# A change to a kernel

A Trainium2 kernel in raw Bass. Each change is traced through the code before it is run; then its result is given, and at the end why.

## The inputs

From the reference program:

~~~python
kernel_name = 'mk_seq_postln_d1_jaxref_r4_a786d5'
_drawn_inputs = setup_inputs
def setup_inputs(seed: int=0):
    np.random.seed(seed)
    _w = jnp.asarray
    def _L0_attn_setup():
        import jax, jax.numpy as jnp
        import numpy as np
        B, N, E, H = (2, 512, 256, 16)
        D = E // H
        LN_EPS = 1e-05
        key = jax.random.key(seed)
        k1, k2 = jax.random.split(key)
        x = jax.random.normal(k1, (B, N, E), dtype=jnp.float32)
        gamma = jnp.ones((E,), dtype=jnp.float32)
        beta = jnp.zeros((E,), dtype=jnp.float32)
        w_qkv = jax.random.normal(k2, (3 * E, E), dtype=jnp.float32) * E ** (-0.5)
        return {'x': x, 'gamma': gamma, 'beta': beta, 'w_qkv': w_qkv}
    _L0_attn_in = _L0_attn_setup()
    def _L0_ffn_setup():
        import jax, jax.numpy as jnp
        import numpy as np
        D_IN, D_HID = (256, 1024)
        def _ternary(key, shape):
            return jax.random.randint(key, shape, -1, 2).astype(jnp.float32)
        def _tlin(x, w, s):
            return jnp.einsum('bsi,oi->bso', x, w) * s
        key = jax.random.key(seed)
        ks = jax.random.split(key, 12)
        inv = lambda fan: 1.0 / np.sqrt(fan).astype(np.float32)
        return {'x': jax.random.normal(ks[0], (4, 512, D_IN), dtype=jnp.float32), 'w1_w': _ternary(ks[1], (D_HID, D_IN)), 'w1_s': jax.random.uniform(ks[2], (D_HID,), dtype=jnp.float32) * inv(D_IN), 'w2_w': _ternary(ks[3], (D_HID, D_IN)), 'w2_s': jax.random.uniform(ks[4], (D_HID,), dtype=jnp.float32) * inv(D_IN), 'h1_w': _ternary(ks[5], (D_HID, D_HID)), 'h1_s': jax.random.uniform(ks[6], (D_HID,), dtype=jnp.float32) * inv(D_HID), 'h2_w': _ternary(ks[7], (D_HID, D_HID)), 'h2_s': jax.random.uniform(ks[8], (D_HID,), dtype=jnp.float32) * inv(D_HID), 'w3_w': _ternary(ks[9], (D_IN, D_HID)), 'w3_s': jax.random.uniform(ks[10], (D_IN,), dtype=jnp.float32) * inv(D_HID)}
    _L0_ffn_in = _L0_ffn_setup()
    _d = {'L0_attn_x': _L0_attn_in['x'], 'L0_attn_gamma': _L0_attn_in['gamma'], 'L0_attn_beta': _L0_attn_in['beta'], 'L0_attn_w_qkv': _L0_attn_in['w_qkv'], 'L0_ffn_w1_w': _L0_ffn_in['w1_w'], 'L0_ffn_w1_s': _L0_ffn_in['w1_s'], 'L0_ffn_w2_w': _L0_ffn_in['w2_w'], 'L0_ffn_w2_s': _L0_ffn_in['w2_s'], 'L0_ffn_h1_w': _L0_ffn_in['h1_w'], 'L0_ffn_h1_s': _L0_ffn_in['h1_s'], 'L0_ffn_h2_w': _L0_ffn_in['h2_w'], 'L0_ffn_h2_s': _L0_ffn_in['h2_s'], 'L0_ffn_w3_w': _L0_ffn_in['w3_w'], 'L0_ffn_w3_s': _L0_ffn_in['w3_s']}
    _x0 = _d['L0_attn_x']
    _d['L0_attn_x'] = jax.random.normal(jax.random.fold_in(jax.random.key(seed), 1), (1, 4096, 256), dtype=_x0.dtype)
    del _x0
    return _d
def setup_inputs(seed=0):
    import zlib
    import numpy as np
    out = dict(_drawn_inputs(seed))
    spreads = {'L0_attn_gamma': (1.0, 0.2), 'L0_attn_beta': (0.0, 0.1)}
    factors = {'L0_ffn_w1_w': 8.0,
     'L0_ffn_w1_s': 8.0,
     'L0_ffn_w2_w': 8.0,
     'L0_ffn_w2_s': 8.0,
     'L0_ffn_h1_w': 8.0,
     'L0_ffn_h1_s': 8.0,
     'L0_ffn_h2_w': 8.0,
     'L0_ffn_h2_s': 8.0,
     'L0_ffn_w3_w': 8.0,
     'L0_ffn_w3_s': 8.0}
    for name, (base, spread) in spreads.items():
        noise = np.random.default_rng([zlib.crc32(name.encode()), seed]).standard_normal(out[name].shape)
        drawn = base * np.exp(spread * noise) if base else spread * noise
        out[name] = jnp.asarray(drawn.astype(out[name].dtype))
    for name, factor in factors.items():
        out[name] = (out[name] * factor).astype(out[name].dtype)
    return out
~~~

## The kernel

This version passes the check below. Parts that the changes do not touch are left out, as marked.

~~~python
import math
import concourse.bass as bass
from concourse import mybir
from contextlib import ExitStack
fp32 = mybir.dt.float32
fp32r = mybir.dt.float32r
int32 = mybir.dt.int32
ALU = mybir.AluOpType
ACT = mybir.ActivationFunctionType
AX = mybir.AxisListType
S, E, H, FF = 4096, 256, 16, 1024
D = E // H
P = 128
EC, FC = E // P, FF // P
QB = 512
NJ = S // QB
TI = QB // P
G, GH = 4, 4
GE = GH * D
NB = G * NJ
# ... lines 21 to 26 left out
VW = D + 1
# ... lines 28 to 32 left out
NX = 6
NPB = 3
NRING = 7
# ... lines 36 to 42 stand in the diff
FIRST = 4
BLOCK = 32
# ... lines 45 to 51 stand in the diff
def steps_of(B):
    return TI * (B % NJ + 1) - 1
START = [sum(steps_of(b) for b in range(B)) for B in range(NB + 1)]
# ... lines 55 to 64 left out
def maxima_of(B):
    if B < INTRO_QK:
# ... lines 67 to 70 left out
class Schedule:
    def __init__(self):
        self.items = [(B, n) for B in range(NB) for n in range(len(maxima_of(B)))]
        self.index = {item: at for at, item in enumerate(self.items)}
# ... lines 75 to 81 stand in the diff
            while s > 0 and ahead < STACK_AHEAD:
                s -= 1
                ahead += sum(self.cost(*item) for item in per_step[s])
            s = max(s, START[B - NQ + 1] if B >= NQ else 0)
            assert s < first
            if B < NJ:
                for stage, lead in (("scale", SCALE_LEAD), ("norm", NORM_LEAD)):
                    after.setdefault(max(0, s - lead), []).append((stage, B))
            after.setdefault(s, []).append(("qk", B))
        for B in range(1, NB):
# ... lines 92 to 102 stand in the diff
            for item in per_step[s]:
                units.append(("unit",) + item)
                if item[1] == len(maxima_of(item[0])) - 1:
                    units.append(("rowmax", item[0]))
            half = (len(units) + 1) // 2
            self.ops += units[:half]
            self.ops += after.get(s, [])
            if s > 0 and t == 0:
# ... lines 111 to 121 stand in the diff
        self.count()
    def issue_order(self):
        step, found = 0, []
        for op in self.ops:
            if op[0] == "score":
                step = op[1]
            if op[0] in ISSUED:
                found.append((step + ISSUED[op[0]], op))
        self.issues = [op for _, op in sorted(found, key=lambda f: f[0])]
    def relays(self):
        self.relay, after = {}, False
        for op in self.ops:
            if op[0] == "score" or op[0] in COPIED:
                after = False
            if op[0] == "av":
                after = True
            if op[0] == "unit" and after:
                after = False
# ... lines 140 to 149 left out
        return (1, 0) if (B, n) in self.relay else (0, 1)
    def take_banks(self):
        now, act, dve, ended = 0.0, 0.0, 0.0, {}
        back, holder = [0.0] * NRING, [None] * NRING
# ... lines 154 to 160 stand in the diff
            return n
        def by_scalar(n, ready, length):
            nonlocal act
            act = max(act, ready) + length
            back[n] = act + 180
        for op in self.ops:
# ... lines 167 to 206 left out
    def intro(self):
        ops = self.ops
        first = [("unit", 0, n) for n in range(len(maxima_of(0)))]
        second = [("unit", 1, n) for n in range(INTRO_UNITS)]
        half = len(first) // 2
# ... lines 212 to 217 left out
    def spread(self):
# ... lines 219 to 226 left out
        for s in range(len(STEPS)):
# ... lines 228 to 235 left out
            while at < len(queue) and done + costs[at] / 2 <= goal + 1e-9:
                items.append(queue[at])
                done += costs[at]
                at += 1
            if s in due:
                while done < due[s] - 1e-9:
                    items.append(queue[at])
                    done += costs[at]
                    at += 1
            out.append(items)
        assert at == len(queue)
# ... lines 247 to 254 stand in the diff
def block_kernel(nc, x, gamma, beta, wqk, wv, w1, s1, w2, s2, h1w, h1s, h2w, h2s, w3, s3, out):
    with ExitStack() as ctx:
        def sb(name, shape, dt=fp32):
            return ctx.enter_context(nc.sbuf_tensor(name, shape, dt))
        xres = sb("xres", [P, S // P, E])
        ident = sb("ident", [P, P])
# ... lines 261 to 273 left out
        banks = [ctx.enter_context(nc.psum_tensor(f"bank{i}", [P, 512], fp32)) for i in range(8)]
# ... lines 275 to 289 left out
def attend(nc, x, gamma, beta, wqk, wv, xres, ident, eps, KB, QX, banks, ff_weights, low_bits, early, x1T, x1_mean,
           x1_rstd, ff_scales, scales, w3_scale, first_done):
    with ExitStack() as ctx:
        def sem(name):
            return ctx.enter_context(nc.semaphore(name))
        def sb(name, shape, dt=fp32):
            return ctx.enter_context(nc.sbuf_tensor(name, shape, dt))
# ... lines 297 to 302 left out
        V = sb("V", [P, NV * TI, VH, VW])
        PR = sb("PR", [P, NPB, GH, QB])
        wg = sb("wg", [P, 2, EC, 2 * GE])
        wvg = sb("wvg", [P, G // 2, EC, 2 * GE])
# ... lines 307 to 309 left out
        acc_sb = sb("acc_sb", [P, QB])
        mx_sb = sb("mx_sb", [P, NRB, QB])
        pm = sb("pm", [P, 2, TI, 2, 2, NJ])
        rowmax = sb("rowmax", [P, NX, TI, 2, 2])
# ... lines 314 to 321 stand in the diff
        sign = sb("sign", [P, 2])
        table = sb("table", [P, 1])
        picked = sb("picked", [P, 2])
# ... lines 325 to 333 left out
        direct_buffers = ((qk_hi, qk_sb), (qk_lo, acc_sb))
# ... lines 335 to 337 left out
        ACC = banks[NRING]
# ... lines 339 to 349 left out
        direct_done = sem("direct_done")
# ... lines 351 to 374 left out
        mrow_done = sem("mrow_done")
        st_ready = sem("st_ready")
        exp_done = sem("exp_done")
# ... lines 378 to 385 stand in the diff
        first_chunk = sem("first_chunk")
        x1_stat = sem("x1_stat")
        x1_root = sem("x1_root")
# ... lines 389 to 408 left out
        def ring_bank(*use):
            return banks[PLAN.bank[use]]
        def st_count(s, h):
            return GH * s + h + 1
        def mx_count(B, n, a):
            return PLAN.mx[B, n, a]
        def qk_count(B):
            return B - INTRO_QK + 1
        def stack_count(B):
# ... lines 418 to 423 stand in the diff
        CUTS = [0]
        for B, t in STEPS:
            CUTS.append(CUTS[-1] + (t >= TI * (B % NJ)))
# ... lines 427 to 434 left out
        def _(sp):
            def stack(B):
                if B >= NQ:
                    sp.wait_ge(st_ready, st_count(START[B - NQ + 1] - 1, GH - 1))
                if B >= NK:
                    last = B - NK - (B - NK) % NJ + NJ - 1
                    t = min(TI * ((B - NK) % NJ) + TI, steps_of(last)) - 1
                    sp.wait_ge(st_ready, st_count(START[last] + t, GH - 1))
# ... lines 443 to 448 left out
            def fill(B, a, part, q_rows, k_rows, done):
                for to, at, stacked_rows in ((q_slot(B), 0, q_rows), (k_slot(B), GE, k_rows)):
                    for r in stacked_rows:
                        lo = HALF * a + D * r
                        sp.dma_start(to[lo:lo + D, :, :].rearrange("d p q -> d (p q)").bitcast(fp32),
                                     part[at + 2 * D * a:at + 2 * D * (a + 1), :].bitcast(fp32)).then_inc(done, 16)
# ... lines 455 to 473 left out
            def turn_max(B):
                sp.wait_ge(mx_turned, B + 1)
                if B >= NM:
                    sp.wait_ge(st_ready, st_count(START[B - NM + 1] - 1, GH - 1))
                for a in range(2):
                    for b in range(P // BLOCK):
# ... lines 480 to 486 stand in the diff
                    stack(op[1])
                    if op[1] % NJ == 0 and op[1] < NB - NJ:
                        load_weights(op[1] // NJ + 1)
# ... lines 490 to 493 left out
            sp.dma_start(w3_scale[:, :], ff_scales[4].rearrange("(o e) -> o e", o=1).broadcast_to([P, E]))\
              .then_inc(scale_load, 16)
            for n, chunk in enumerate(weight_chunks()):
# ... lines 497 to 499 left out
                if n >= 3:
                    sp.wait_ge(or_done, n - 2)
                sp.dma_start(chunks[n % 2], chunk).then_inc(chunk_load[n % 2], 16)
            sp.wait_ge(or_done, n_chunks + 2)
            sp.dma_start(low_row[:, :], low_part[:, :]).then_inc(row_load, 16)
            sp.wait_ge(scale_load, 16 * 5)
            sp.wait_ge(hi_stacked, stack_count(NB - 1))
            sp.wait_ge(lo_stacked, stack_count(NB - 1))
            for g in range(2, G):
                sp.wait_ge(wg_load[g], 16)
        @block.gpsimd
        def _(pool):
            pool.memset(ident[:, :], 0.0).then_inc(zeroed, 1)
            pool.memset(below[:, :], 0.0).then_inc(zeroed, 1)
            pool.memset(qscale[:, :], float(D) ** -0.5).then_inc(zeroed, 1)
            pool.memset(eps[:, :], EPS).then_inc(consts, 1)
            pool.wait_ge(zeroed, 3)
            pool.affine_select(out=ident[:, :], in_=ident[:, :], compare_op=ALU.not_equal, fill=1.0, base=0,
# ... lines 518 to 522 left out
            pool.memset(V[:, :, :, D:VW], 1.0).then_inc(consts, 1)
# ... lines 524 to 531 left out
            def normalise(c):
                pool.wait_ge(rstd_done, 3)
                pool.wait_ge(xnt_ready, EC * c)
                for i in range(TI):
                    pool.tensor_scalar(xn_of(c)[:, i, :], xres[:, TI * c + i, :], mv[:, c, i, 0:1],
                                       rstd[:, c, i, :], ALU.subtract, ALU.mult).then_inc(xn_done, 1)
            def direct(B, k):
# ... lines 539 to 543 left out
                pool.tensor_tensor(slot[:, p, :], whole[:, :], hi[:, :].bitcast(fp32), ALU.add).then_inc(direct_done, 1)
            def cut(s):
                off, n = offset(*STEPS[s]), len(parts(*STEPS[s]))
                pool.wait_ge(exp_done, st_count(s, GH - 1))
# ... lines 548 to 562 stand in the diff
                    split(op[1])
                if op[0] == "direct":
# ... lines 565 to 570 stand in the diff
                    B, t = STEPS[op[1]]
                    if t >= TI * (B % NJ):
                        cut(op[1])
# ... lines 574 to 579 left out
        def _(act):
            def deviation(n):
                first, last = DEVIATIONS[n]
# ... lines 583 to 587 left out
            def direct(B, k):
# ... lines 589 to 592 left out
                if n >= 2:
                    act.wait_ge(direct_done, n - 1)
# ... lines 595 to 603 left out
            def high_part(B):
                act.wait_ge(qk_ready, qk_count(B))
                if B == INTRO_QK:
                    act.wait_ge(direct_done, 4 * INTRO_QK)
# ... lines 608 to 614 left out
            def copy_v(u):
                act.wait_ge(v_ready, u + 1)
                if u >= NV:
                    last = 2 * NJ * ((u - NV) // NJ) + 2 * NJ - 1
                    act.wait_ge(av_done, START[last] + min(TI * ((u - NV) % NJ) + TI, steps_of(last)))
                act.activation(V[:, TI * (u % NV):TI * (u % NV + 1), :, 0:D],
                               ring_bank("v", u)[:, :].rearrange("p (i h d) -> p i h d", i=TI, h=VH),
                               ACT.Copy).then_inc(v_done, 1)
            def relay(B, n):
# ... lines 624 to 627 left out
                act.activation(mx_sb[:, k % NRB, :], ring_bank("unit", B, n, 0)[:, :], ACT.Copy).then_inc(mx_copied, 1)
            def exponent(s, p):
                B, t = STEPS[s]
                off = offset(B, t)
                if p == 0 and s >= NPB:
                    act.wait_ge(av_done, s - NPB + 1)
                for h in (2 * p, 2 * p + 1):
# ... lines 635 to 653 stand in the diff
            act.wait_ge(wg_load[0], 16)
            for side in range(2):
                for c in range(EC):
                    once = wg[:, 0, c, GE * side:GE * (side + 1)].rearrange("e (a d p o) -> e p a o d", a=2, p=2, o=1)
                    for p in range(2):
                        act.activation(w_rows[:, side, p, c, :].rearrange("e (a r d) -> e a r d", a=2, r=4),
                                       once[:, p, :, :, :].broadcast_to([P, 2, 4, D]), ACT.Copy).then_inc(rows_set, 1)
# ... lines 661 to 663 left out
            for op in PLAN.ops:
                if op[0] == "inverse":
                    deviation(op[1])
                if op[0] == "norm":
                    copy_xnt(op[1])
                if op[0] == "direct":
                    direct(op[1], op[2])
                if op[0] == "qk":
                    high_part(op[1])
                if op[0] == "v":
                    copy_v(op[1])
                if op[0] == "unit" and op[1:] in PLAN.relay:
# ... lines 676 to 685 stand in the diff
            def statistics(c):
                dve.wait_ge(x_load[c], 16)
                if c > 0:
                    dve.wait_ge(stat_done, 2 * TI * c)
                for i in range(TI):
                    dve.bn_stats(stats[:, i, :], xres[:, TI * c + i, :]).then_inc(stat_done, 1)
# ... lines 692 to 694 left out
            def inverse(n):
                first, last = DEVIATIONS[n]
                dve.wait_ge(std_done, n + 1)
                dve.reciprocal(rstd[:, first:last, :, :], std[:, first:last, :, :]).then_inc(rstd_done, 1)
            def normalise(c):
                dve.wait_ge(rstd_done, 1 if c == 0 else 2)
                for i in range(TI):
                    dve.tensor_scalar(xn_of(c)[:, i, :], xres[:, TI * c + i, :], mv[:, c, i, 0:1],
                                      rstd[:, c, i, :], ALU.subtract, ALU.mult).then_inc(xn_done, 1)
            def maximum(B, n):
# ... lines 705 to 707 left out
                for a in PLAN.heads(B, n):
# ... lines 709 to 718 left out
                    own = bank[:, 0:P * (i + 1)]
# ... lines 720 to 729 left out
            def negate_maximum(B):
# ... lines 731 to 734 left out
                dve.tensor_scalar(column[:, :, :, :, 0], rowmax[:, B % NX, :, :, :], -1.0, None, ALU.mult)\
                   .then_inc(mneg_hi, 1)
                dve.wait_ge(mneg_hi, B + 1)
                dve.scalar_tensor_tensor(out=column[:, :, :, :, 1], in0=rowmax[:, B % NX, :, :, :], scalar=-1.0,
                                         in1=column[:, :, :, :, 0].bitcast(fp32), op0=ALU.mult, op1=ALU.subtract)\
                   .then_inc(mneg_done, 1)
                dve.wait_ge(mneg_done, B + 1)
                if B >= 1:
# ... lines 743 to 751 stand in the diff
                    dve.bn_stats(stats[:, i, :], xres[:, i, :]).then_inc(x1_stat, 1)
                dve.wait_ge(x1_stat, TI)
                for i in range(TI):
                    dve.bn_aggr(x1_mean[:, i, :], stats[:, i, :]).then_inc(x1_stat, 1)
            def x1_inverse():
                value, turn = std[:, 0, :, :], std[:, 1, :, :]
                dve.wait_ge(x1_stat, 2 * TI)
                dve.tensor_scalar(value, x1_mean[:, :, 1:2], EPS, None, ALU.add).then_inc(x1_root, 1)
                dve.wait_ge(x1_root, 1)
                dve.tensor_scalar(turn.bitcast(int32), value.bitcast(int32), 1, None, ALU.logical_shift_right)\
                   .then_inc(x1_root, 1)
                dve.wait_ge(x1_root, 2)
                dve.tensor_scalar(x1_rstd[:, :, :].bitcast(int32), turn.bitcast(int32), -1.0, ROOT_BITS,
                                  ALU.mult, ALU.add).then_inc(x1_root, 1)
                for n in range(NEWTON):
                    dve.wait_ge(x1_root, 3 * n + 3)
                    dve.scalar_tensor_tensor(out=turn, in0=x1_rstd[:, :, :], scalar=-0.5, in1=x1_rstd[:, :, :],
                                             op0=ALU.mult, op1=ALU.mult).then_inc(x1_root, 1)
                    dve.wait_ge(x1_root, 3 * n + 4)
                    dve.tensor_tensor(turn, turn, value, ALU.mult).then_inc(x1_root, 1)
                    dve.wait_ge(x1_root, 3 * n + 5)
                    dve.scalar_tensor_tensor(out=x1_rstd[:, :, :], in0=turn, scalar=1.5, in1=x1_rstd[:, :, :],
                                             op0=ALU.add, op1=ALU.mult).then_inc(x1_root, 1)
            def x1_normalise():
                dve.wait_ge(x1_root, 3 * NEWTON + 3)
                for i in range(TI):
                    dve.tensor_scalar(xn_one[:, i, :], xres[:, i, :], x1_mean[:, i, 0:1], x1_rstd[:, i, :],
                                      ALU.subtract, ALU.mult).then_inc(x1_done, 1)
            def x1T_parts():
                dve.wait_ge(st_ready, st_count(START[NB - 2] - 1, GH - 1))
                for f in range(EC):
                    dve.wait_ge(x1t_ready, f + 1)
                    dve.tensor_copy(x1T[:, 0, f, :], ring_bank("x1_turn", f)[:, :]).then_inc(x1t_hi, 1)
                    dve.wait_ge(x1t_hi, f + 1)
                    dve.tensor_tensor(x1T[:, 1, f, :], ring_bank("x1_turn", f)[:, :], x1T[:, 0, f, :].bitcast(fp32),
                                      ALU.subtract).then_inc(x1t_lo, 1)
# ... lines 788 to 803 left out
            def constants():
                dve.memset(ACC[:, :], 0.0).then_inc(acc_zero, 1)
# ... lines 806 to 810 left out
                for p in range(2):
                    dve.wait_ge(picked_done, p + 1)
                    dve.tensor_copy(ones[:, p, :], picked[:, p:p + 1].broadcast_to([P, P])).then_inc(ones_done, 1)
# ... lines 814 to 818 left out
                for side, scale in ((0, float(D) ** -0.5), (1, 1.0)):
# ... lines 820 to 822 left out
                    dve.tensor_scalar(sign[:, side:side + 1], low_rows[:, side:side + 1], -2.0 * scale, scale, ALU.mult,
                                      ALU.add).then_inc(rows_done, 1)
            constants()
            dve.wait_ge(consts, 7)
            for op in PLAN.ops:
# ... lines 828 to 833 left out
                if op[0] == "unit":
                    maximum(op[1], op[2])
                if op[0] == "rowmax":
# ... lines 837 to 843 stand in the diff
                if op[0] == "x1":
                    x1_statistics()
                    x1_inverse()
                    x1_normalise()
                if op[0] == "x1_turn":
                    x1T_parts()
        @block.tensor
        def _(pe):
            def ring_free(*use):
                former = PLAN.former[use]
                if former is None:
                    return
                if former[0] == "score":
                    pe.wait_ge(exp_done, st_count(former[1], former[2]))
                if former[0] == "unit":
                    if PLAN.relayed(*former[1:]):
                        pe.wait_ge(mx_copied, PLAN.relay[former[1:3]] + 1)
                    else:
                        pe.wait_ge(mx_done, mx_count(*former[1:]))
                if former[0] == "norm":
                    pe.wait_ge(xnt_done, EC * former[1] + former[2] + 1)
                if former[0] == "qk":
                    pe.wait_ge(qk_copied, qk_count(former[1]))
                if former[0] == "direct":
# ... lines 868 to 875 stand in the diff
                pe.wait_ge(consts, 3)
                for _ in range(WARM):
                    pe.matmul(ring_bank("norm", 0, 0)[:, :], ident[:, :], below[:, :], start=True, stop=True)
            def transpose_xn(c):
                pe.wait_ge(xn_done, TI * (c + 1))
                for f in range(EC):
                    ring_free("norm", c, f)
                    for i in range(TI):
                        last = pe.transpose(ring_bank("norm", c, f)[:, P * i:P * (i + 1)],
                                            xn_of(c)[:, i, P * f:P * (f + 1)], ident[:, :])
# ... lines 886 to 920 left out
            def maximum(B, n):
                i, c, p = maxima_of(B)[n]
                width = max_width(B, i, c)
                if B < INTRO_QK and (i, c) == (0, 0):
                    pe.wait_ge(direct_done, 4 * B + 2 * p + 2)
# ... lines 926 to 952 left out
            def product(s):
                B, t = STEPS[s]
                if t == 0:
                    pe.wait_ge(v_done, v_unit(B) + 1)
                    if B >= 1:
                        pe.wait_ge(acc_done, B)
                pe.wait_ge(exp_done, st_count(s, GH - 1))
# ... lines 960 to 966 left out
                last.then_inc(av_done, 1)
            def transpose_x1():
                pe.wait_ge(x1_done, TI)
                for f in range(EC):
                    ring_free("x1_turn", f)
                    for i in range(TI):
                        last = pe.transpose(ring_bank("x1_turn", f)[:, P * i:P * (i + 1)],
                                            xn_one[:, i, P * f:P * (f + 1)], ident[:, :])
                    last.then_inc(x1t_ready, 1)
            def first_unit(n):
# ... lines 977 to 980 left out
                for c in range(EC):
                    if n == 0:
                        pe.wait_ge(x1t_lo, c + 1)
                    if c == 0:
                        ring_free("first", n)
                    for part in range(2):
# ... lines 987 to 999 stand in the diff
            for op in PLAN.ops:
                if op[0] == "norm":
                    transpose_xn(op[1])
                if op[0] == "qk":
# ... lines 1004 to 1006 left out
                if op[0] == "direct":
# ... lines 1008 to 1013 left out
                    maximum(op[1], op[2])
                if op[0] == "score":
# ... lines 1016 to 1023 stand in the diff
                    first_unit(op[1])
def feed_forward_exact(nc, h1w, h2w, out, xres, ident, eps, banks, x1T, early, early_load, x1_mean, x1_rstd0,
                       s_sb, s3_sb, first_done):
    with ExitStack() as ctx:
        def sem(name):
            return ctx.enter_context(nc.semaphore("e_" + name))
        def sb(name, shape, dt=fp32):
            return ctx.enter_context(nc.sbuf_tensor("e_" + name, shape, dt))
        NB = NJ
# ... lines 1033 to 1043 left out
        turned = sb("turned", [P, TI * E])
# ... lines 1045 to 1081 left out
        def program():
            block = ctx_b.enter_context(nc.Block())
            @block.sync
            def _(sp):
                def move(T):
# ... lines 1087 to 1091 left out
                    for c in range(NT):
                        for r in range(NT):
                            for f in range(EC):
                                sp.dma_start(target[BLOCK * r:BLOCK * (r + 1), c, :, f, :],
                                             source[BLOCK * c:BLOCK * (c + 1), r, :, f, :]).then_inc(x1_moved, 16)
# ... lines 1097 to 1112 left out
            def _(act):
# ... lines 1114 to 1122 left out
                def copy_x1T(T):
                    for f in range(EC):
                        act.wait_ge(x1_moved, moved(T))
                        act.activation(x1T[:, 0, f, :], x1_rows[:, f, :], ACT.Copy).then_inc(x1t_hi, 1)
                def gated_hi(T, o):
                    act.wait_ge(glu_done, FC * T + o + 1)
                    act.activation(hid[:, T % 2, 0, o, :], tmp[:, unit(T, o) % NTMP, :], ACT.Copy).then_inc(hi_done, 1)
# ... lines 1130 to 1132 left out
                for T in range(NB):
                    for o in range(FC):
                        if FC * T + 2 * o < FIRST:
                            act.wait_ge(first_done, 2 * o + 2)
                        else:
                            act.wait_ge(glu_ready, FC * T + o + 1 - FIRST // 2)
# ... lines 1139 to 1160 left out
            def _(dve):
# ... lines 1162 to 1169 left out
                def x1_normalise(T):
                    dve.wait_ge(x1_std, T)
                    dve.reciprocal(rstd[:, :, :], std[:, :, :]).then_inc(x1_rstd, 1)
                    dve.wait_ge(x1_rstd, T)
                    for i in range(TI):
                        own = tokens(T)[i]
                        dve.tensor_scalar(own, own, mv[:, i, 0:1], rstd[:, i, :],
                                          ALU.subtract, ALU.mult).then_inc(x1_kept, 1)
# ... lines 1178 to 1191 left out
                def y_read(T):
                    if T > 0:
                        dve.wait_ge(stored, 16 * T)
                    for i in range(TI):
                        dve.wait_ge(y_ready, TI * T + i + 1)
                        dve.tensor_tensor(y[:, i, :], RING[2 + i][:, 0:E], s3_sb[:, :], ALU.mult).then_inc(y_done, 1)
                def y_statistics(T):
                    for i in range(TI):
                        dve.wait_ge(y_done, TI * T + i + 1)
                        dve.wait_ge(x1_kept, TI * T + i + 1)
                        dve.tensor_tensor(y[:, i, :], y[:, i, :], tokens(T)[i], ALU.add).then_inc(y_stat, 1)
# ... lines 1203 to 1208 left out
                def y_normalise(T):
                    dve.wait_ge(y_std, T + 1)
                    dve.reciprocal(yrstd[:, :, :], ystd[:, :, :]).then_inc(y_rstd, 1)
# ... lines 1212 to 1216 left out
                def keep_first():
                    for i in range(TI):
                        own = tokens(0)[i]
                        dve.tensor_scalar(own, own, x1_mean[:, i, 0:1], x1_rstd0[:, i, :], ALU.subtract, ALU.mult)\
                           .then_inc(x1_kept, 1)
                def y_last(i):
                    T = NB - 1
                    dve.wait_ge(y_ready, TI * T + i + 1)
                    dve.tensor_tensor(y[:, i, :], RING[2 + i][:, 0:E], s3_sb[:, :], ALU.mult).then_inc(y_done, 1)
                    dve.wait_ge(y_done, TI * T + i + 1)
                    dve.wait_ge(x1_kept, TI * T + i + 1)
                    dve.tensor_tensor(y[:, i, :], y[:, i, :], tokens(T)[i], ALU.add).then_inc(y_stat, 1)
# ... lines 1229 to 1232 left out
                def normalise_last(i):
                    dve.wait_ge(y_std, NB + i)
                    dve.reciprocal(yrstd[:, i, :], ystd[:, i, :]).then_inc(y_rstd, 1)
                    dve.wait_ge(y_rstd, NB + i)
                    dve.tensor_scalar(y[:, i, :], y[:, i, :], ymv[:, i, 0:1], yrstd[:, i, :],
                                      ALU.subtract, ALU.mult).then_inc(o_done, 1)
                for T in range(NB):
                    if T > 0:
                        y_read(T - 1)
                    for o in range(FC):
                        u = unit(T, o)
                        dve.wait_ge(silu_done, FC * T + o + 1)
                        dve.scalar_tensor_tensor(out=tmp[:, u % NTMP, :], in0=RING[2 * (o % 3) + 1][:, :],
                                                 scalar=s_sb[:, 1, o:o + 1], in1=tmp[:, u % NTMP, :],
                                                 op0=ALU.mult, op1=ALU.mult).then_inc(glu_done, 1)
# ... lines 1248 to 1275 left out
            def _(pe):
                for loaded in early_load:
                    pe.wait_ge(loaded, 16)
                for T in range(NB):
# ... lines 1280 to 1311 left out
                    order = [(i, c) for c in range(FC) for i in range(TI)]
                    if T == NB - 1:
                        order = sorted(order)
# ... lines 1315 to 1326 left out
def feed_forward(nc, w1, s1, w2, s2, h1w, h1s, h2w, h2s, w3, s3, out, xres, ident, eps, banks):
    with ExitStack() as ctx:
        sems = []
        def sem(name, kept=False):
            s = ctx.enter_context(nc.semaphore(name))
            if not kept:
                sems.append(s)
            return s
        def sb(name, shape, dt=fp32):
            return ctx.enter_context(nc.sbuf_tensor(name, shape, dt))
        NB = 1
# ... lines 1338 to 1361 left out
        w_load = [sem(f"w_load{i}", kept=True) for i in range(5)]
        s_load = sem("s_load", kept=True)
# ... lines 1364 to 1381 left out
        def program(b):
# ... lines 1383 to 1391 left out
            def _(act):
                def copy_x1T(T):
                    for f in range(EC):
                        act.wait_ge(x1t_ready, EC * T + f + 1)
                        act.activation(x1T[:, T, f, :], TB[f][:, :], ACT.Copy).then_inc(x1t_done, 1)
# ... lines 1397 to 1426 left out
            def _(dve):
                def layernorm_x1(T):
# ... lines 1429 to 1436 left out
                    dve.reciprocal(rstd[:, :, :], std[:, :, :]).then_inc(x1_rstd, 1)
                    dve.wait_ge(x1_rstd, T + 1)
                    for i in range(TI):
                        dve.tensor_scalar(x1[:, T, i, :], tok[i], mv[:, i, 0:1], rstd[:, i, :],
                                          ALU.subtract, ALU.mult).then_inc(x1_done, 1)
                def gated(T):
                    for o in range(FC):
                        n = FC * T + o
                        dve.wait_ge(silu_done, n + 1)
                        dve.scalar_tensor_tensor(out=hid[:, 0, o, :], in0=RING[2 * (o % 3) + 1][:, :],
                                                 scalar=s_sb[:, 1, o:o + 1], in1=gate[:, n % 2, :],
                                                 op0=ALU.mult, op1=ALU.mult).then_inc(glu_done, 1)
                def residual(T):
                    for i in range(TI):
                        dve.wait_ge(y_ready, TI * T + i + 1)
                        dve.tensor_tensor(y[:, T, i, :], RING[2 + i][:, 0:E], s3_sb[:, :], ALU.mult).then_inc(y_done, 1)
                    for i in range(TI):
                        dve.wait_ge(y_done, TI * T + i + 1)
                        dve.tensor_tensor(y[:, T, i, :], y[:, T, i, :], x1[:, T, i, :], ALU.add).then_inc(y_stat, 1)
# ... lines 1456 to 1461 left out
                def output(T):
                    dve.wait_ge(y_std, T + 1)
                    dve.reciprocal(yrstd[:, :, :], ystd[:, :, :]).then_inc(y_rstd, 1)
# ... lines 1465 to 1541 left out
def kernel(**inputs):
# ... lines 1543 to 1547 left out
    qk = w[0:2].transpose(1, 6, 5, 0, 3, 4, 2).reshape(G, P, EC, 2 * GE)
# ... lines 1549 to 1564 left out
    for name, a in laid.items():
        a = _np.ascontiguousarray(a)
        arrays[f"in_{name}_dram"] = a
        args.append(nc.dram_tensor(f"in_{name}_dram", a.shape, _mybir.dt.from_np(a.dtype), kind="ExternalInput").ap())
    for i, (shape, dtype) in enumerate(_OUTS):
        args.append(nc.dram_tensor(f"out_{i}_dram", shape, _mybir.dt.from_np(_np.dtype(dtype)), kind="ExternalOutput").ap())
# ... lines 1571 to 1573 left out
~~~

## The check

Each version is built for the chip and then run in the instruction-level simulator with its race detector on. The run must end, and the outputs must be finite and agree with the reference within bounds. A version can fail by a data race, a semaphore race, a deadlock, NaN or inf, wrong values, a read of memory that it has not written, or a refusal by the build. The simulator fills memory that was never written with NaN and refuses most reads of bytes that still belong to an earlier tile. The race detector takes semaphore waits and drains, with what follows from them, as order. Queue order serves between TensorE's matmuls and transposes, except in the row-tile case below; on another engine it does not order a compute instruction's write after an earlier compute instruction's read, whatever the distance. It also counts as data races, when nothing orders them, two engines on one PSUM bank and 32-partition quadrant, reads included; two matmuls from different row tiles of one tiling mode into one bank and quadrant; and two Pool instructions in which different Q7 cores both read or both write the same 16 partitions, the cores being counted from each operand's start partition. A wait on an engine's compute instruction covers its earlier compute instructions. Most reads of SBUF or PSUM bytes last written under another tensor's name are refused, padding included.

## Change 1, to the kernel above

~~~diff
--- before.py
+++ after.py
@@ -36,7 +36,7 @@
 NRB = 3
 MAX_AHEAD = 3
 STACK_AHEAD = 8.0
-LENGTHS = {"qk": (1900, 1100), "v": (1900, 500), "acc": (600, 400), "direct": (1750, 1200)}
+LENGTHS = {"qk": (1900, 1100), "v": (1900, 500), "direct": (1750, 1200)}
 DEVIATIONS = ((0, 1), (1, 3), (3, NJ))
 WARM = 5
 INTRO_UNITS = 6
@@ -45,7 +45,7 @@
 NORM_AT, SPLIT_AT = 5, 14
 ROOT_BITS = float(0x5F3759DF)
 NEWTON = 3
-COPIED = ("norm", "qk", "v", "acc", "acc_copy")
+COPIED = ("norm", "qk", "v")
 ISSUED = {"qk": 1, "neg": 0, "turn": 0.5}
 INTRO_QK = 2
 SCALE_LEAD, NORM_LEAD = 4, 2
@@ -75,7 +75,7 @@
         self.ops = []
         self.intro()
         per_step = self.spread()
-        after, turns, last = {}, {}, {}
+        after, last = {}, {}
         for B in range(INTRO_QK + 1, NB):
             first = next(s for s, items in enumerate(per_step) if any(b == B for b, _ in items))
             ahead, s = 0.0, first
@@ -92,11 +92,8 @@
             if B // NJ % 2 == 0:
                 after.setdefault(START[B] - MAX_AHEAD, []).append(("v", v_unit(B)))
             last.setdefault(START[B] - MAX_AHEAD, []).append(("neg", B))
-            if B >= 2:
-                turns.setdefault(START[B] - MAX_AHEAD + 1, []).append(("acc", B - 2))
-                last.setdefault(START[B] - MAX_AHEAD + 2, []).append(("out", B - 2))
-        after.setdefault(START[NB - 1] + 1, []).append(("acc", NB - 2))
-        last.setdefault(START[NB - 1] + 2, []).append(("out", NB - 2))
+            last.setdefault(START[B], []).append(("turn", B - 1))
+            last.setdefault(min(START[B] + 2, START[B + 1] - 1), []).append(("out", B - 1))
         for s, (B, t) in enumerate(STEPS):
             self.ops += [("score", s, 0), ("score", s, 1)]
             units = []
@@ -111,11 +108,11 @@
                 self.ops += [("av", s - 2), ("av", s - 1), ("acc_copy", B - 1)]
             elif s > 0 and t < steps_of(B) - 1:
                 self.ops.append(("av", s - 1))
-            self.ops += units[half:] + turns.get(s, []) + last.get(s, [])
+            self.ops += units[half:] + last.get(s, [])
             if (B, t) == (NB - 1, 4):
                 self.ops += [("x1",), ("test",)]
         self.ops += [("x1_turn",), ("av", len(STEPS) - 2), ("av", len(STEPS) - 1), ("acc_copy", NB - 1),
-                     ("first", 0), ("acc", NB - 1), ("out", NB - 1)]
+                     ("first", 0), ("turn", NB - 1), ("out", NB - 1)]
         self.ops += [("first", n) for n in range(1, FIRST)]
         self.relays()
         self.issue_order()
@@ -154,7 +151,7 @@
         bank, former = {}, {}
         def take(use):
             nonlocal now
-            kept = {("acc", NB - 1): FIRST, ("x1_turn", 0): 2, ("x1_turn", 1): 2}.get(use, 0)
+            kept = {("x1_turn", 0): 2, ("x1_turn", 1): 2}.get(use, 0)
             n = use[1] if use[0] == "first" else min(range(kept, NRING), key=lambda n: back[n])
             now = max(now, back[n] + 105)
             bank[use], former[use], holder[n], back[n] = n, holder[n], use, math.inf
@@ -247,8 +244,8 @@
         return out
     def count(self):
         self.bank, self.former = self.take_banks()
-        self.order = {kind: [op[1] for op in self.ops if op[0] == kind] for kind in ("qk", "v", "acc", "norm")}
-        for kind in ("qk", "v", "acc"):
+        self.order = {kind: [op[1] for op in self.ops if op[0] == kind] for kind in ("qk", "v", "norm")}
+        for kind in ("qk", "v"):
             first = INTRO_QK if kind == "qk" else 0
             assert self.order[kind] == list(range(first, NU if kind == "v" else NB)), kind
 PLAN = Schedule()
@@ -314,8 +311,9 @@
         mneg = sb("mneg", [P, TI, BLOCK], fp32r)
         mturn = sb("mturn", [P, TI, BLOCK])
         below = sb("below", [P, QB])
-        sums = sb("sums", [P, TI, GH, VW])
-        recip = sb("recip", [P, TI, GH, 1])
+        attn_t = sb("attn_t", [P, P // BLOCK, TI, D])
+        attn = sb("attn", [P, GH, TI, D])
+        recip = sb("recip", [P, TI, P // BLOCK, 1])
         qscale = sb("qscale", [P, 1])
         low_rows = sb("low_rows", [P, 2])
         pick = sb("pick", [P, 2])
@@ -378,8 +376,7 @@
         cut_done = sem("cut_done")
         av_done = sem("av_done")
         acc_done = sem("acc_done")
-        at_ready = sem("at_ready")
-        sums_done = sem("sums_done")
+        attn_moved = sem("attn_moved")
         recip_done = sem("recip_done")
         attn_done = sem("attn_done")
         res_done = sem("res_done")
@@ -418,6 +415,8 @@
             return 8 * 16 * qk_count(B)
         def mrow_count(B):
             return 16 * 2 * (P // BLOCK) * (B + 1)
+        def attn_count(B):
+            return 16 * GH * (P // BLOCK) * (B + 1)
         def xn_of(c):
             return xn_two[:, c - 1, :, :] if c in (1, 2) else xn_one[:, :, :]
         relays = list(PLAN.relay)
@@ -480,7 +479,17 @@
                         target = MR[HALF * a:HALF * a + 4, B % NM, :].rearrange("r (i b q) -> r b i q", i=TI, q=BLOCK)
                         sp.dma_start(target[:, b, :, :].bitcast(fp32), mturn[BLOCK * b + 4 * a:BLOCK * b + 4 * a + 4, :, :])\
                           .then_inc(mrow_done, 16)
+            def move_attention(B):
+                sp.wait_ge(attn_done, B + 1)
+                if B >= 1:
+                    sp.wait_ge(res_done, B)
+                for h in range(GH):
+                    for b in range(P // BLOCK):
+                        sp.dma_start(attn[BLOCK * b:BLOCK * (b + 1), h, :, :],
+                                     attn_t[BLOCK * h:BLOCK * (h + 1), b, :, :]).then_inc(attn_moved, 16)
             for op in PLAN.issues:
+                if op[0] == "turn":
+                    move_attention(op[1])
                 if op[0] == "neg":
                     turn_max(op[1])
                 if op[0] == "qk":
@@ -548,15 +557,18 @@
                 corners = PR[:, s % NPB, :, off:off + n * P].rearrange("k h (n q) -> k h n q", n=n)
                 pool.affine_select(out=corners, in_=corners, compare_op=ALU.is_ge, fill=0.0, base=0,
                                    pattern=[[0, GH], [0, n], [1, P]], channel_multiplier=-1).then_inc(cut_done, 1)
+            def scale_attention(B):
+                pool.wait_ge(recip_done, B + 1)
+                if B >= 1:
+                    pool.wait_ge(attn_moved, attn_count(B - 1))
+                turned = acc_sb[:, :].rearrange("r (i b w) -> r b i w", i=TI, w=BLOCK)[:, :, :, 0:D]
+                by = recip[:, :, :, :].rearrange("r i b o -> r b i o").broadcast_to([P, P // BLOCK, TI, D])
+                pool.tensor_tensor(attn_t[:, :, :, :], turned, by, ALU.mult).then_inc(attn_done, 1)
             def attention_out(B):
                 g, j = divmod(B, NJ)
-                pool.wait_ge(recip_done, B + 1)
-                attn = sums[:, :, :, 0:D]
-                pool.tensor_tensor(attn, attn, recip[:, :, :, :].broadcast_to([P, TI, GH, D]), ALU.mult)\
-                    .then_inc(attn_done, 1)
-                pool.wait_ge(attn_done, B + 1)
-                own = xres[:, TI * j:TI * (j + 1), GE * g:GE * (g + 1)].rearrange("p i (h d) -> p i h d", h=GH)
-                pool.tensor_tensor(own, own, attn, ALU.add)\
+                pool.wait_ge(attn_moved, attn_count(B))
+                own = xres[:, TI * j:TI * (j + 1), GE * g:GE * (g + 1)].rearrange("p i (h d) -> p h i d", h=GH)
+                pool.tensor_tensor(own, own, attn[:, :, :, :], ALU.add)\
                     .then_inc(res_done, 1)
             for op in PLAN.ops:
                 if op[0] == "qk":
@@ -565,6 +577,8 @@
                     direct(op[1], op[2])
                 if op[0] == "scale" and op[1] > 2:
                     normalise(op[1])
+                if op[0] == "turn":
+                    scale_attention(op[1])
                 if op[0] == "out":
                     attention_out(op[1])
                 if op[0] == "score" and op[2] == 1:
@@ -635,19 +649,6 @@
                     act.wait_ge(st_ready, st_count(s, h))
                     act.activation(PR[:, s % NPB, h, off:QB], ring_bank("score", s, h)[:, off:QB],
                                    ACT.Exp).then_inc(exp_done, 1)
-            def copy_acc(B):
-                act.wait_ge(av_done, START[B + 1])
-                if B == 0:
-                    act.wait_ge(direct_done, 4 * INTRO_QK)
-                if B >= 1:
-                    act.wait_ge(at_ready, B)
-                act.activation(acc_sb[:, :], ACC[:, :], ACT.Copy).then_inc(acc_done, 1)
-            def copy_sums(B):
-                act.wait_ge(at_ready, B + 1)
-                if B >= 1:
-                    act.wait_ge(res_done, B)
-                turned = ring_bank("acc", B)[:, :].rearrange("p (i h w) -> p i h w", i=TI, h=GH)
-                act.activation(sums[:, :, :, :], turned[:, :, :, 0:VW], ACT.Copy).then_inc(sums_done, 1)
             act.wait_ge(consts, 1)
             act.activation(table[:, :], eps[:, :], ACT.Sqrt).then_inc(tabled, 1)
             act.wait_ge(tabled, 1)
@@ -676,10 +677,6 @@
                     relay(op[1], op[2])
                 if op[0] == "score":
                     exponent(op[1], op[2])
-                if op[0] == "acc_copy":
-                    copy_acc(op[1])
-                if op[0] == "acc":
-                    copy_sums(op[1])
             act.activation(table[:, :], eps[:, :], ACT.Silu).then_inc(tabled, 1)
         @block.vector
         def _(dve):
@@ -743,9 +740,17 @@
                     dve.wait_ge(mrow_done, mrow_count(B - 1))
                 dve.transpose(mturn[:, :, :].rearrange("q i c -> q (i c)"),
                               mneg[:, :, :].bitcast(fp32).rearrange("q i c -> q (i c)")).then_inc(mx_turned, 1)
+            def turn_acc(B):
+                dve.wait_ge(av_done, START[B + 1])
+                if B == 0:
+                    dve.wait_ge(direct_done, 4 * INTRO_QK)
+                if B >= 1:
+                    dve.wait_ge(attn_done, B)
+                dve.transpose(acc_sb[:, :], ACC[:, :]).then_inc(acc_done, 1)
             def invert_sums(B):
-                dve.wait_ge(sums_done, B + 1)
-                dve.reciprocal(recip[:, :, :, :], sums[:, :, :, D:VW]).then_inc(recip_done, 1)
+                dve.wait_ge(acc_done, B + 1)
+                turned = acc_sb[:, :].rearrange("r (i b w) -> r i b w", i=TI, w=BLOCK)
+                dve.reciprocal(recip[:, :, :, :], turned[:, :, :, D:VW]).then_inc(recip_done, 1)
             def x1_statistics():
                 dve.wait_ge(res_done, NB - NJ + 1)
                 for i in range(TI):
@@ -837,7 +842,9 @@
                     row_maximum(op[1])
                 if op[0] == "neg":
                     negate_maximum(op[1])
-                if op[0] == "out":
+                if op[0] == "acc_copy":
+                    turn_acc(op[1])
+                if op[0] == "turn":
                     invert_sums(op[1])
                 if op[0] == "test":
                     test_weights()
@@ -868,8 +875,6 @@
                     pe.wait_ge(direct_copied, 2 * (4 * former[1] + former[2] + 1))
                 if former[0] == "v":
                     pe.wait_ge(v_done, former[1] + 1)
-                if former[0] == "acc":
-                    pe.wait_ge(sums_done, former[1] + 1)
                 if former[0] == "x1_turn":
                     pe.wait_ge(x1t_lo, former[1] + 1)
             def warm():
@@ -987,13 +992,6 @@
                         last = pe.matmul(ring_bank("first", n)[:, :], w[:, c, P * o:P * (o + 1)], x1T[:, part, c, :],
                                          start=(c == 0 and part == 0), stop=(c == EC - 1 and part == 1))
                 last.then_inc(first_done, 1)
-            def transpose_acc(B):
-                ring_free("acc", B)
-                pe.wait_ge(acc_done, B + 1)
-                for i in range(TI):
-                    last = pe.transpose(ring_bank("acc", B)[:, P * i:P * (i + 1)], acc_sb[:, P * i:P * (i + 1)],
-                                        ident[:, :])
-                last.then_inc(at_ready, 1)
             pe.wait_ge(consts, 2)
             pe.wait_ge(ones_done, 2)
             pe.wait_ge(acc_zero, 1)
@@ -1016,8 +1014,6 @@
                     score(op[1], op[2])
                 if op[0] == "av":
                     product(op[1])
-                if op[0] == "acc":
-                    transpose_acc(op[1])
                 if op[0] == "x1_turn":
                     transpose_x1()
                 if op[0] == "first":
~~~

### Trace

1. The hunks in order.
- `LENGTHS`, `COPIED`: "acc" and "acc_copy" drop out of the plan's tables.
- `Schedule.__init__`: the `turns` dict and "acc" ops go. ("turn", B-1) is added at START[B], and ("out", B-1) at START[B]+2. The tail becomes `("first", 0), ("turn", NB - 1), ("out", NB - 1)`.
- `take`: the kept entry for acc goes. `count`: order "acc" goes.
- Buffers: `sums` out, `attn_t` and `attn` in, `recip` is [P, TI, 4, 1].
- Semaphores: `at_ready` and `sums_done` out, `attn_moved` in, with `attn_count`.
- SP: `move_attention` at "turn". Pool: `scale_attention` at "turn", new `attention_out` at "out".
- ACT: `copy_acc` and `copy_sums` go. DVE: `turn_acc` at "acc_copy", `invert_sums` at "turn".
- PE: `transpose_acc` and the acc case of `ring_free` go.

2. Does the block transpose give the layout that is read? ACC has 32-partition blocks by head h (row 32h+w) and 512 query columns, as the new indices assume. The Trainium skill's Vector engine page says the DVE transpose works on independent 32×32 blocks. So acc_sb[32h+r, 32c+w] = ACC[32h+w, 32c+r], with c = 4i+b. `"r (i b w) -> r i b w"` with w=32 matches, and column D=16 is the sum of query 128i+32b+r. `recip` is [128,4,4,1], as is the slice. `scale_attention` has shape [128, b 4, i 4, d 16] on all three operands. The DMA puts attn_t[32h+r, b] into attn[32b+r, h], so partition 32b+r is the query in its tile. `own` is "p h i d", equal to attn's shape. Values agree.

3. Are the operands legal? DVE reads ACC in PSUM and writes SBUF in fp32; one PSUM input is allowed. Pool touches acc_sb, recip, attn_t, attn and xres, all SBUF. Each tensor_tensor operand has three free dims. The DMAs step partitions in dim 0 only: 32 partitions, then i, d. Rows 17 to 31 of each ACC block hold `dve.memset(ACC[:, :], 0.0)`, and `copy_acc` read the same whole bank before. Space: +2048 bytes for attn_t and attn, −1088 for sums, recip unchanged at 64: +960. The total cannot be formed.

4. Is acc_sb reused safely? turn_acc(0) waits `direct_done, 4 * INTRO_QK` = 8, the Pool reads in the intro. turn_acc(B) for B=1 waits attn_done 1; scale_attention(0) raised it after waiting recip_done 1, so DVE's own read in invert_sums(0) is covered as well. invert_sums(B) rewrites recip after acc_done B+1, hence after attn_done B. attn_t is rewritten after attn_moved 16·16·B, a full count; attn after res_done B, which is attention_out(B-1). PE's product at t=0 waits `acc_done, B`, so ACC is not written under the DVE read. No race found here.

5. Does any middle block cycle? Take B=9. acc_copy(8) and turn(8) both fall at START[9], acc_copy first. SP's key for turn(8) is START[9]+0.5. A qk op at that step has key START[9]+1, and those at earlier steps come at or before START[9]. Units at a step need only qk ops of earlier steps (`assert s < first`), so DVE reaches turn(8) without a stack that SP holds behind the move. out(8) at START[9]+2 waits attn_count(8), from a move already queued. For neg(10), MAX_AHEAD=3 puts it at START[10]-3, and steps_of(9)=7, so it lies after. For B=8, neg(9) is at START[8], key +0, ahead of the move on SP, while DVE does turn(7) then neg(9): SP waits for mx_turned, and DVE's turn(7) needs no SP item behind it. Middle blocks run.

6. The last block. In self.ops the sequence is: at (NB-1, 4), that is (31, 4), `("x1",), ("test",)`; after all steps `("x1_turn",), av, av, ("acc_copy", 31), ("first", 0), ("turn", 31), ("out", 31)`. DVE walks PLAN.ops in order, so it runs `test_weights()` before turn_acc(31) and invert_sums(31). What does the test need from SP? SP feeds the weight test with `sp.dma_start(chunks[n % 2], chunk).then_inc(chunk_load[n % 2], 16)`, paced by `sp.wait_ge(or_done, n - 2)`, then loads `low_row` after `or_done, n_chunks + 2`. These lines stand at the indentation outside `for op in PLAN.issues:`, after it. So SP must end its issue loop before it loads chunk 0.

7. What ends that loop now? "turn" is in `ISSUED` with 0.5, so ("turn", 31) becomes an issue with the key of the last step plus 0.5. Before the change no "turn" op existed, and SP's last issue was the neg or qk work for block 31, done before (31, 4). Now SP runs move_attention(31): `sp.wait_ge(attn_done, B + 1)` = 32.

8. Follow the 32nd attn_done. Pool's scale_attention(31) waits `recip_done` 32. DVE's invert_sums(31) gives it, after acc_done 32 from turn_acc(31). Both stand behind test_weights() on DVE. Its body, lines 788 to 803, is left out. The chunks must be loaded before they can be combined, and the only printed loads lie behind move_attention(31). So SP waits for attn_done 32, Pool for recip_done 32, and DVE for chunk_load of the first chunk: a closed cycle.

9. Can anything break it? Lines 490 to 493 and 497 to 499 are left out, but the printed chunk loop starts at n=0 from `enumerate(weight_chunks())`. Were the combining on another engine, the printed dispatch would not have `test_weights()` on DVE. The earlier form escaped because SP never waited for attention: ACT, PE and Pool finished block 31 while SP fed the chunks. The move for block 30 is safe, since turn(30) at START[31] comes before (31, 4).

10. Remaining places. `first` banks 0 to 3 may have x1_turn as former, and `ring_free` waits x1t_lo for it. x1_statistics waits res_done 25, from out(24) at START[25]+2, long before. Nothing there fails earlier.

11. Weighing: layout, shapes and semaphores of blocks 0 to 30 hold. The last block closes a cycle SP → Pool → DVE → SP, on every schedule, since each engine's stream is fixed. The doubt left is the unseen body of test_weights. The forecast is a hang late in the attention block.

Verdict before the run: it deadlocks (chance of passing: 10 in 100).

### Result

The version deadlocked.

~~~text
DeadlockException: Deadlock detected!
simulate(): machine quiescent with 5 timeline(s) still parked — deadlock:
  Core 0: DVE waits for SP, SP waits for PL, PL waits for DVE.
  The program has branches, so an instruction said to be still to come may never run.
  Core 0: DVE is stuck at I-13738 (EventSemaphore, just before kernel.py:799): first_chunk (Sem160) is 0 and must be >= 16. SP I-1556 (DMACopy, kernel.py:507) would add 16, but comes 23 instructions after I-1532, where SP is stuck.
  Core 0: SP is stuck at I-1532 (EventSemaphore, just before kernel.py:488): attn_done (Sem158) is 31 and must be >= 32. PL I-2087 (TensorTensor, kernel.py:566) would add 1, but comes 1 instruction after I-2086, where PL is stuck.
  Core 0: PL is stuck at I-2086 (EventSemaphore, just before kernel.py:566): recip_done (Sem157) is 31 and must be >= 32. DVE I-13789 (Reciprocal, kernel.py:753) would add 1, but comes 31 instructions after I-13738, where DVE is stuck.
  Core 0: PE is stuck at I-28677 (EventSemaphore, just before kernel.py:992): x1t_lo (Sem166) is 0 and must be >= 1. DVE I-13780 (TensorTensor, kernel.py:791) would add 1, but comes 26 instructions after I-13738, where DVE is stuck; 1 more instruction would add to it.
  Core 0: ACT is stuck at I-28705 (EventSemaphore, just before kernel.py:275): barrier_Pool_Activation_PE_DVE_SP_release (Sem97) is 0 and must be >= 1. PL I-28714 (EventSemaphore, just before kernel.py:275) would add 4, but comes 7 instructions after I-2086, where PL is stuck; 6 more instructions would add to it.
~~~

## Trying a fix

Steps 7 to 9 found this cycle: DVE waits for first_chunk 16, SP for attn_done 32, Pool for recip_done 32. A repair can let SP issue the weight chunks and low_row before move_attention(31), and still issue that move; the moves of blocks 0 to 30 keep their places.

~~~diff
--- before.py
+++ after.py
@@ -489,5 +489,5 @@
                                      attn_t[BLOCK * h:BLOCK * (h + 1), b, :, :]).then_inc(attn_moved, 16)
             for op in PLAN.issues:
-                if op[0] == "turn":
+                if op[0] == "turn" and op[1] < NB - 1:
                     move_attention(op[1])
                 if op[0] == "neg":
@@ -512,4 +512,5 @@
             sp.wait_ge(or_done, n_chunks + 2)
             sp.dma_start(low_row[:, :], low_part[:, :]).then_inc(row_load, 16)
+            move_attention(NB - 1)
             sp.wait_ge(scale_load, 16 * 5)
             sp.wait_ge(hi_stacked, stack_count(NB - 1))
~~~

With the chunks and low_row issued first, the test can finish, DVE reaches turn_acc(31) and invert_sums(31), and Pool raises attn_done to 32 for the late move. The 16 moves still bring attn_moved to attn_count(31), so the last attention_out runs. The risk is a left-out line of the test that depends on block 31, or a race or wrong value that the hang hid. The layout and buffer waits hold by the trace, so a pass is likely. Chance of passing: 84 in 100.

The patched version passed the check.

The pass confirms that the program ends, with no race reported and outputs within bounds; the patched version was not run on a chip. No wait is dropped, and the load that DVE waits for no longer stands behind SP's wait for attn_done 32, so the cycle is gone. The last attention move now stands behind `or_done, n_chunks + 2`; DVE takes `turn_acc(31)` after `test_weights()` in any case. The try says that steps 7 to 9 found the wait for first_chunk; step 8 named chunk_load, and the message gave first_chunk. No other printed place needs the same mend. The two hunks were only run together.

## Why change 1 failed

The rule that decides comes from the code: each engine takes its stream in the written order. `self.ops` puts `("test",)` ahead of the tail's `("turn", NB - 1)`, and SP ends its loop over `PLAN.issues` before the loop over `weight_chunks()`. The passing kernel had the same chunk loop, but SP had no attention move to wait for.

A chip would likely hang too (not run): the Trainium skill's hang page names unsatisfiable semaphore waits as a cause.

The trace in hindsight. Steps 6 and 7 decided it, with the chain of step 8 from SP through Pool to DVE.

Step 8 is false in "DVE for chunk_load of the first chunk": DVE waits for first_chunk, raised by an SP DMA among the left-out lines. The cycle is the same.

Step 10 is false in "`first` banks 0 to 3 may have x1_turn as former": `kept` is 2 for x1_turn, so only banks 2 and 3 can.

Step 9 is false in "ACT, PE and Pool finished block 31 while SP fed the chunks". In the passing kernel, PE's `("first", 0)` waited for x1t_lo, which DVE raises after the test, and `transpose_acc(31)` stood behind it. `copy_sums(31)` on ACT, `invert_sums(31)` on DVE and Pool's `attention_out(31)` followed from that. Block 31 therefore ended after the test.

Steps 8 and 9 rested on the left-out body of `test_weights`. The first result settles that it waits on SP's loads, and the pass of the patched version shows that it needs nothing from the last attention move.

To carry over. When a change adds a wait to an engine's queue, check what that queue still has to issue afterwards, and whether whatever must satisfy the wait itself waits first, directly or through other engines, for one of those later instructions; check the last block by itself.
